# A change to a kernel

A Trainium2 kernel in raw Bass. Each change is traced through the code before it is run; then its result is given, and at the end why.

## The inputs

From the reference program:

~~~python
kernel_name = 'mk_hybrid_d1_jaxref_r4_f2c84c'
~~~

The reference program's inputs, by name, type and shape:

~~~text
L0_attn_a_X: float32 [4, 2048, 256]
L0_attn_a_q_proj: float32 [256, 256]
L0_attn_a_k_proj: float32 [256, 256]
L0_attn_a_v_proj: float32 [256, 256]
L0_attn_a_o_proj: float32 [256, 256]
L0_attn_b_W_k: float32 [256, 256]
L0_attn_b_W_v: float32 [256, 256]
L0_attn_b_W_c: float32 [256, 256]
L0_attn_b_leaky_key_beta: float32 [1, 16, 1, 1]
L0_attn_b_key_scale: float32 [1, 16, 1, 1]
L0_attn_b_v_coef: float32 [1, 16, 1, 1]
L0_attn_b_val_scale: float32 [1, 16, 1, 1]
L0_ffn_W_r: float32 [256, 256]
L0_ffn_W_k: float32 [256, 256]
L0_ffn_W_v: float32 [256, 256]
L0_ffn_mu_r: float32 [256]
L0_ffn_mu_k: float32 [256]
~~~

## The kernel

This version passes the check below. Parts that the changes do not touch are left out, as marked.

~~~python
from contextlib import ExitStack
import concourse.bass as bass
from concourse import mybir
F32 = mybir.dt.float32
BF16 = mybir.dt.bfloat16
I32 = mybir.dt.int32
ACT = mybir.ActivationFunctionType
ALU = mybir.AluOpType
AX_X = mybir.AxisListType.X
P = 128
B, S, D, H = 4, 2048, 256, 16
DK = D // H
KT = D // P
NT = S // P
CH = 512
NCH = S // CH
TB = CH // P
HG = 4
NHG = H // HG
HS = 32
EPS = 1e-5
NORM_EPS = 1e-10
SCALE = {"A": DK ** -0.5, "B": 1.0}
EXP_SCALING = 10.0
KEY_SCALE_MAX = 11.090339630053647
SAFE = 64.0
NEG = -1.0e30
FLOOR = -1.0e20
K_PART = (0, 1, 2, 0, 1, 0)
Q_PART = (0, 0, 0, 1, 1, 2)
PART_RUNS = ((0, 0, 0, 3), (0, 3, 0, 2), (0, 5, 0, 1), (1, 0, 0, 1), (1, 1, 0, 1), (1, 2, 0, 2), (1, 4, 1, 2))
assert all((K_PART, Q_PART)[_s][_r:_r + _n] == tuple(range(_p, _p + _n)) for _s, _r, _p, _n in PART_RUNS)
MROW = DK * len(K_PART)
KROWS = MROW + 3
RSQRT_MAGIC = 0x5F3759DF
WQ, WK, WV, WO, FR, FK, FV, BK, BV, BC = range(10)
# ... lines 37 to 50 left out
GB = 2
NS_BUF = 3
NP_BUF = 6
BANKS = score_banks()
GROUPS = [BANKS[0:1], BANKS[1:2]] + [BANKS[i:i + GB] for i in range(2, len(BANKS), GB)]
NG = len(GROUPS)
GROUP_END = [sum(len(grp) for grp in GROUPS[:g + 1]) for g in range(NG)]
BANK_AT = [(g, n) for g, grp in enumerate(GROUPS) for n in range(len(grp))]
DIAG = [[(g, grp[0][-1][5], len(grp[0])) for g, grp in enumerate(GROUPS) if grp[0][0][0] == qc and grp[0][0][1] >= TB * qc]
        for qc in range(NCH)]
DIAG_GROUPS = [g for groups in DIAG for g, _, _ in groups]
ND = len(DIAG_GROUPS)
# ... lines 63 to 76 left out
VALUE_SETS = value_sets()
LAST_GROUP = [max(BANK_AT[i][0] for st, _, _ in VALUE_SETS for i, u in st if u[0] == qc) for qc in range(NCH)]
TURN_GROUP = [g + 4 for g in LAST_GROUP]
LOADS = len(PART_RUNS) + 2
FIRST_LOADS = [LOADS] + [len(PART_RUNS)] * (NCH - 1)
assert NG % NS_BUF == 0 and 2 * NG % NP_BUF == 0
MAX_GB = 2
MAX_BUF = NS_BUF * GB // MAX_GB
assert MAX_GB == GB
MAX_PIECES = []
# ... lines 87 to 91 left out
NMP = len(MAX_PIECES)
FIRST_O = [LAST_GROUP[NCH - 2] + 6, LAST_GROUP[NCH - 2] + 9]
FIRST_PROJ = [LAST_GROUP[NCH - 2] + 12, LAST_GROUP[NCH - 2] + 14]
FIRST_LN = [LAST_GROUP[NCH - 2] + 24, LAST_GROUP[NCH - 2] + 27]
FIRST_BANK = 6 + NCH % 2
assert FIRST_LN[1] + 2 < NG
DVE_STEPS = 1024
def hybrid_kernel(nc, t, out):
    with ExitStack() as ctx:
        def sb(name, shape, dt=F32):
            return ctx.enter_context(nc.sbuf_tensor(name, shape, dt))
        def sem(name):
            return ctx.enter_context(nc.semaphore(name))
        part_d = {"A": nc.dram_tensor("part_a", (2, 3 * DK, H, S), BF16, kind="Internal").ap(),
                  "B": nc.dram_tensor("part_b", (1, 3 * DK, H, S), BF16, kind="Internal").ap()}
        rows_d = nc.dram_tensor("max_rows", (2, 3, HG * S), BF16, kind="Internal").ap()
# ... lines 108 to 111 left out
        o_tok = sb("o_tok", [P, NT, D])
# ... lines 113 to 117 left out
        ident = sb("ident", [P, P])
# ... lines 119 to 132 left out
        nw_v = sb("nw_v", [P, P])
# ... lines 134 to 148 left out
        def f32_view(ap):
            return ap.bitcast(F32)
        low = f32_view(stage[:, 0:2, :].rearrange("p a n -> p (a n)"))
        high = f32_view(stage[:, 2:4, :].rearrange("p a n -> p (a n)"))
        def low_buf(i):
            return low[:, i * 1024:(i + 1) * 1024]
        xnt = [low_buf(i).rearrange("p (t d) -> p t d", t=TB) for i in range(2)]
        x_r = low_buf(2).rearrange("p (k n) -> p k n", k=KT)
        first_oT = x_r
        x_k = low_buf(3).rearrange("p (k n) -> p k n", k=KT)
        k_act = low_buf(4).rearrange("p (k n) -> p k n", k=KT)
        r_gate = low_buf(5).rearrange("p (t d) -> p t d", t=TB)
        x_diff = low_buf(6).rearrange("p (k n) -> p k n", k=KT)
        xn3T = low_buf(7).rearrange("p (k n) -> p k n", k=KT)
        kT = high[:, 0:KT * S].rearrange("p (k n) -> p k n", k=KT)
        vT = high[:, KT * S:2 * KT * S].rearrange("p (k n) -> p k n", k=KT)
        w_nat = high[:, 0:10 * 512].rearrange("p (w m d) -> p w m d", w=10, m=KT)
        xnt_a = [o_tok[:, TB * i:TB * (i + 1), :] for i in range(2)]
        sq_k, sq_v = (o_tok[:, TB * i:TB * (i + 1), :].rearrange("p t d -> p (t d)") for i in range(2))
        kn_tok = o_tok[:, 2 * TB:3 * TB, :]
        v_mix = o_tok[:, 3 * TB:4 * TB, :].rearrange("p t d -> p (t d)").rearrange("p (k n) -> p k n", k=KT)
        pf = probs[:, :, :].rearrange("p a n -> p (a n)")
        parts = [pf[:, at:at + 768].bitcast(BF16).rearrange("p (r n) -> p r n", r=3) for at in (0, 768)]
        parts += [last_parts[:, i] for i in range(2)]
        oT = pf[:, 1536:2560].rearrange("p (k n) -> p k n", k=KT)
        v_diff = oT
        sq_b = [pf[:, 3072 + i * 256:3328 + i * 256].bitcast(BF16) for i in range(4)]
        rest = [pf[:, 4096 + i * CH:4096 + (i + 1) * CH] for i in range(2)]
        ps = ctx.enter_context(nc.psum_tensor("ps", [P, 8, CH], F32))
        def bank2(i):
            return ps[:, i:i + 2, :].rearrange("p a n -> p (a n)")
        def ffn_bank(p, c):
            return 6 if p == 1 and c + 1 < NCH else 2
        def tok_bank(bk0, tb):
            return ps[:, bk0 + tb // 2, (tb % 2) * D:(tb % 2 + 1) * D]
        s_w = [sem(f"weight_loaded{i}") for i in range(10)]
        s_par = sem("params_loaded")
        s_rows_set = sem("max_rows_set")
        s_rows = sem("max_rows_stored")
        s_ident = sem("identity_built")
        s_const = sem("constants_built")
        s_pool = sem("pool_step")
        s_wt_ps = sem("weight_transposed")
# ... lines 192 to 233 left out
        s_x2 = sem("ffn_residual")
        s_kb = sem("b_keys_in_psum")
        s_kraw = sem("b_keys_copied")
        s_vb = sem("b_values_in_psum")
        s_vraw = sem("b_values_copied")
        s_scan = sem("b_keys_decayed")
        s_vd = sem("b_value_difference")
        s_vm = sem("b_values_mixed")
        s_kt = sem("b_keys_token_major")
        s_vt = sem("b_values_token_major")
        s_sqk = sem("b_key_squares")
        s_sqv = sem("b_value_squares")
        s_kn = sem("b_keys_normed")
        s_vall = sem("b_values_normed")
        s_vtok = sem("b_values_in_place")
        s_vfac = sem("b_value_factors")
        s_knT = sem("b_keys_channel_major")
        s_hB = sem("b_key_high_part")
        s_r1B = sem("b_key_rest")
        s_midB = sem("b_key_mid_part")
        s_lowB = sem("b_key_low_part")
        s_partsB = [sem(f"b_key_stored{i}") for i in range(4)]
        s_out = [sem(f"out_stored{c}") for c in range(NCH)]
        s_held = sem("wait_passed")
        att = {}
        for a in "AB":
            att[a] = {n: sem(f"{n}_{a}") for n in (
                "kq0", "kq1", *(f"kq_first{c}" for c in range(NCH)), "scores", "probs", "p_free", "vst",
                "masked", "o_ev", "o_T", "o_free", "o_step", "mx_scores", "mx_used", "mx_col", "mx_T", "mx_step", "mx_row",
                "mx_dma")}
        def held(eng):
            eng.sem_inc(s_held, 1)
        def at_most(value, high):
            return nc.s_assert_within(value, 0, high, skip_runtime_bounds_check_because="the branch excludes the last pass")
        block = ctx.enter_context(nc.Block())
        @block.sync
        def _(sp):
# ... lines 271 to 290 left out
            def load_parts(a, u, hg, cols, done):
                for side, r, part, n in PART_RUNS:
                    src = part_d[a][(1 - side) if a == "A" else 0, part * DK:(part + n) * DK,
                                    bass.ds(hg * HG, HG), cols]
                    dst = stage[r * DK:(r + n) * DK, 2 * u + side, :].rearrange("e (j n) -> e j n", j=HG)[:, :, cols]
                    sp.dma_start(dst, src).then_inc(att[a][done], 16)
            def load_rows(a, u, done):
                for side in range(2):
                    sp.dma_start(stage[MROW:KROWS, 2 * u + side, :], rows_d[side]).then_inc(att[a][done], 16)
            def load_group(a, u, hg, inst):
                sp.wait_ge(att[a]["p_free"], (inst + 1) * NG)
                held(sp)
                load_parts(a, u, hg, slice(0, S), f"kq{u}")
                load_rows(a, u, f"kq{u}")
# ... lines 305 to 320 left out
            def attend(a, b):
                with sp.Fori(0, NHG // 2) as g:
                    inst = b * NHG + g * 2
                    maxima_rows(a, 0, g * 2, inst)
                    load_group(a, 1, g * 2 + 1, inst + 1)
                    maxima_rows(a, 1, g * 2 + 1, inst + 1)
                    with sp.If(g < NHG // 2 - 1):
                        load_group(a, 0, at_most(g * 2 + 2, NHG - 1), inst + 2)
            def store_part(a, side, m, i, c, done):
                for r in range(3):
                    sp.dma_start(part_d[a][side, r * DK:(r + 1) * DK, m * (H // KT):(m + 1) * (H // KT),
                                           c * CH:(c + 1) * CH].rearrange("e h n -> h e n"),
                                 parts[i][:, r, :]).then_inc(done, 16)
            def load_x(b, c):
                sp.dma_start(x_res[:, TB * c:TB * (c + 1), :],
                             x_d[bass.ds(b, 1), c].rearrange("o p t d -> (o p) t d")).then_inc(s_x[c], 16)
            with sp.Fori(0, B) as b:
                load_rows("A", 0, "kq_first0")
                for c in range(NCH):
                    for i in range(4):
                        sp.wait_ge(s_low, (b * NCH + c) * 4 + i + 1)
                        store_part("A", i % 2, i // 2, i, c, s_parts[i])
                        if i == (1 if c + 1 == NCH else 3):
                            for side in range(2):
                                sp.wait_ge(s_parts[side], (b * NCH + c + 1) * 48)
                            load_parts("A", 0, 0, slice(c * CH, (c + 1) * CH), f"kq_first{c}")
                for i in range(4):
# ... lines 348 to 378 left out
        def _(pool):
            steps = [0]
            def step(ins):
                steps[0] += 1
                ins.then_inc(s_pool, 1)
            def settle():
                pool.wait_ge(s_pool, steps[0])
            step(pool.memset(ident[:, :], 0.0))
# ... lines 387 to 423 left out
            def low_part(mid_ready, base, i, buf, done):
                pool.wait_ge(mid_ready, base + i + 1)
                pool.tensor_tensor(parts[buf][:, 2, :], rest[i % 2], parts[buf][:, 1, :],
                                   ALU.subtract).then_inc(done, 1)
            def attend(a, b, g):
                sm = att[a]
                for u in range(2):
                    inst = b * NHG + g * 2 + u
                    pool.wait_ge(sm["p_free"], (inst + 1) * NG)
                    held(pool)
                    for c in range(NCH):
                        pool.tensor_copy(
                            v_st[:, u, TB * c:TB * (c + 1), :, 0:DK],
                            v_all[:, TB * c:TB * (c + 1), bass.ds((g * 2 + u) * HG * DK, HG * DK)]
                            .rearrange("p t (j e) -> p t j e", j=HG)).then_inc(sm["vst"], 1)
            def mix(b, p):
                for c in range(NCH):
                    f = b * 2 * NCH + p * NCH + c
                    pool.wait_ge(s_lnC["ffn"], f + 1)
                    now, before = xnT[:, :, c * CH + 1:c * CH + 1 + CH], xnT[:, :, c * CH:c * CH + CH]
                    if c >= 1:
                        pool.wait_ge(s_xr, f)
                    for kt in range(KT):
                        pool.tensor_tensor(x_diff[:, kt, :], now[:, kt, :], before[:, kt, :],
                                           ALU.subtract).then_inc(s_diff, 1)
                    pool.wait_ge(s_relu, f + 1)
                    pool.tensor_tensor(k_act, k_act, k_act, ALU.mult).then_inc(s_kact, 1)
            with pool.Fori(0, B) as b:
                def low_keys(c):
                    for i in range(2):
                        low_part(s_midB, (b * NCH + c) * 2, i, 2 * (c % 2) + i, s_lowB)
# ... lines 455 to 474 left out
                for c in range(NCH):
# ... lines 476 to 481 left out
                    pool.tensor_tensor(v_chunk, v_chunk, v_fac[:, c % 2, :].unsqueeze(2)
                                       .to_broadcast([P, TB * H, DK]), ALU.mult).then_inc(s_vall, 1)
                    if c >= 1:
                        low_keys(c - 1)
# ... lines 486 to 492 left out
        def _(act):
            for i in range(10):
                act.wait_ge(s_wt_ps, i + 1)
                nc.scalar.copy(wT[:, i].rearrange("p k n -> p (k n)"), ps[:, i % 8, :]).then_inc(s_wt, 1)
            act.wait_ge(s_par, 6 * 16)
            nc.scalar.activation(head_col[:, 0:1], head_col[:, 0:1], ACT.Abs).then_inc(s_hp, 1)
# ... lines 499 to 502 left out
            def channel_major(dst, pair, ready, want, done):
                act.wait_ge(ready, want)
                nc.scalar.copy(dst, ps[:, pair:pair + 2, :]).then_inc(done, 1)
            def mid_part(rest_ready, base, i, buf, done):
                act.wait_ge(rest_ready, base + i + 1)
                nc.scalar.copy(parts[buf][:, 1, :], rest[i % 2]).then_inc(done, 1)
            def ln_copy(kind, n, pair, dst):
                channel_major(dst, pair, s_lnT[kind], n + 1, s_lnC[kind])
            def first_copy(b, p, gi):
                n = b * 2 + p
                f = n * NCH
                src = ps[:, FIRST_BANK, :]
                if gi == FIRST_O[0]:
                    act.wait_ge(s_first_oT, n + 1)
                    nc.scalar.copy(first_oT[:, 0, :], src).then_inc(s_first_oC, 1)
                elif gi == FIRST_O[1]:
                    act.wait_ge(s_oTp, f + 1)
                    nc.scalar.copy(first_oT[:, 1, :], src).then_inc(s_oTc, 1)
                elif gi == FIRST_LN[0]:
                    act.wait_ge(s_first_lnT, n + 1)
                    nc.scalar.copy(xnT[:, 0, 1:1 + CH], src).then_inc(s_first_lnC, 1)
                else:
                    act.wait_ge(s_lnT["ffn"], f + 1)
                    nc.scalar.copy(xnT[:, 1, 1:1 + CH], src).then_inc(s_lnC["ffn"], 1)
            def attend(a, b, g, left_used):
                sm = att[a]
# ... lines 529 to 532 left out
                            act.wait_ge(*left_used)
                        if gi in DIAG_GROUPS:
                            act.wait_ge(sm["masked"], inst * ND + DIAG_GROUPS.index(gi) + 1)
                        else:
                            act.wait_ge(sm["scores"], inst * NG + gi + 1)
                        act.wait_ge(sm["p_free"], P_FREE_0 + inst * NG + gi + 1 - NP_BUF)
                        w = len(grp) * CH
                        nc.scalar.activation(
                            probs[:, (u * NG + gi) % NP_BUF, 0:w],
                            ps[:, GB * (gi % NS_BUF):GB * (gi % NS_BUF) + len(grp), :].rearrange("p a n -> p (a n)"),
                            ACT.Exp, scale=SCALE[a]).then_inc(sm["probs"], 1)
                        if u == 1 and gi - 2 in FIRST_O + FIRST_LN:
                            with act.If(g > NHG // 2 - 2):
                                first_copy(b, "AB".index(a), gi - 2)
            def b_squares(b, c):
                act.wait_ge(s_kt, b * NCH + c + 1)
                nc.scalar.activation(sq_k, bank2(0), ACT.Square).then_inc(s_sqk, 1)
                act.wait_ge(s_vt, b * NCH + c + 1)
                nc.scalar.activation(sq_v, bank2(2), ACT.Square).then_inc(s_sqv, 1)
                nc.scalar.copy(v_all[:, TB * c:TB * (c + 1), :].rearrange("p t d -> p (t d)"),
                               bank2(2)).then_inc(s_vtok, 1)
            def mix(b, p):
                f0 = b * 2 * NCH + p * NCH
                e0 = b * NCH
                def o_copy(c):
                    channel_major(oT, 0, s_oTp, f0 + c + 1, s_oTc)
                def ffn_input(c):
                    ln_copy("ffn", f0 + c, 4, xnT[:, :, c * CH + 1:c * CH + 1 + CH])
                def b_inputs(c):
                    cols = slice(c * CH, (c + 1) * CH)
                    channel_major(vT[:, :, cols], 6, s_vb, e0 + c + 1, s_vraw)
                    channel_major(kT[:, :, cols], 4, s_kb, e0 + c + 1, s_kraw)
                for c in range(NCH):
                    f = f0 + c
                    if c + 1 < NCH:
                        o_copy(c + 1)
                    if p == 0 and c >= 1:
                        ffn_input(c)
                    if p == 0 and c + 1 == NCH:
                        b_inputs(c - 2)
                    act.wait_ge(s_kp, f + 1)
                    nc.scalar.activation(k_act, ps[:, 0:2, :], ACT.Relu).then_inc(s_relu, 1)
                    act.wait_ge(s_rp, f + 1)
                    if c >= 1:
                        act.wait_ge(s_x2, f)
                    nc.scalar.activation(r_gate.rearrange("p t d -> p (t d)"), bank2(6),
                                         ACT.Sigmoid).then_inc(s_sig, 1)
                    if p == 1 and c + 1 < NCH:
                        ffn_input(c + 1)
                    if p == 0 and c >= 1:
                        ln_copy("b", e0 + c - 1, 4, xn3T)
                        if c != NCH - 2:
                            b_inputs(c - 1)
                if p == 0:
                    b_squares(b, 0)
                    ln_copy("b", e0 + NCH - 1, 4, xn3T)
                    b_inputs(NCH - 1)
            with act.Fori(0, B) as b:
                ln_copy("a", b * NCH, 0, xnT[:, :, 1:1 + CH])
                for c in range(NCH):
# ... lines 593 to 607 left out
                    nc.scalar.copy(v_all[:, TB * c:TB * (c + 1), :].rearrange("p t d -> p (t d)"),
                                   bank2(2)).then_inc(s_vcopy, 1)
                for i in range(2):
                    act.wait_ge(s_parts[i], (b + 1) * NCH * 48)
# ... lines 612 to 615 left out
                for c in range(1, NCH + 2):
# ... lines 617 to 622 left out
                    if c <= NCH:
                        buf = 2 * ((c - 1) % 2)
                        for i in range(2):
                            act.wait_ge(s_knT, (e - 1) * 2 + i + 1)
                            if c >= 3:
                                act.wait_ge(s_partsB[buf + i], (b * 2 + (c - 1) // 2) * 48)
                            nc.scalar.copy(parts[buf + i][:, 0, :], ps[:, 4 + buf + i, :]).then_inc(s_hB, 1)
                for i in range(2):
                    act.wait_ge(s_partsB[i], (b + 1) * 96)
# ... lines 632 to 636 left out
        def _(pe):
# ... lines 638 to 658 left out
            def to_channels(bk, src):
                for kt in range(KT):
                    for tb in range(TB):
                        last = pe.transpose(ps[:, bk + kt, tb * P:(tb + 1) * P], src[:, tb, kt * P:(kt + 1) * P],
                                            ident[:, :])
                return last
            def to_tokens(bk, src):
                for tb in range(TB):
                    for kt in range(KT):
                        last = pe.transpose(tok_bank(bk, tb)[:, kt * P:(kt + 1) * P],
                                            src[:, kt, tb * P:(tb + 1) * P], ident[:, :])
                return last
            def project_channels(bk, w, m, src):
                for kt in range(KT):
                    last = pe.matmul(ps[:, bk, :], wT[:, w, kt, m * P:(m + 1) * P], src[:, kt, :],
                                     start=(kt == 0), stop=(kt == KT - 1))
                return last
            def project_tokens(bk, w, src):
                for tb in range(TB):
                    for kt in range(KT):
                        last = pe.matmul(tok_bank(bk, tb), src[:, kt, tb * P:(tb + 1) * P], wT[:, w, kt, :],
                                         start=(kt == 0), stop=(kt == KT - 1))
                return last
            def row_maxima(a, u, j, n, probs_before):
# ... lines 683 to 699 left out
                pe.wait_ge(sm["mx_col"], n + 1)
                pe.transpose(ps[0:NT, 6, 0:P], row_max[:, :], ident[:, :]).then_inc(sm["mx_T"], 1)
                pe.wait_ge(sm["mx_dma"], (n + 1) * 48)
            def first_chunk(b, p, inst, gi):
# ... lines 704 to 706 left out
                def turn_half(src, kt):
                    for tb in range(TB):
                        last = pe.transpose(o[:, tb * P:(tb + 1) * P], src[:, tb, kt * P:(kt + 1) * P], ident[:, :])
                    return last
                def project_half(half):
                    for i in range(TB // 2):
                        tb = half * (TB // 2) + i
                        for kt in range(KT):
                            last = pe.matmul(o[:, i * D:(i + 1) * D], first_oT[:, kt, tb * P:(tb + 1) * P],
                                             wT[:, WO if p == 0 else BC, kt, :], start=(kt == 0), stop=(kt == KT - 1))
                    return last
                if gi == FIRST_O[0]:
                    pe.wait_ge(att["AB"[p]]["o_free"], inst * NCH + NCH + 1)
                    turn_half(o_tok[:, 0:TB, :], 0).then_inc(s_first_oT, 1)
                elif gi == FIRST_O[1]:
                    pe.wait_ge(s_first_oC, n + 1)
                    turn_half(o_tok[:, 0:TB, :], 1).then_inc(s_oTp, 1)
                elif gi == FIRST_PROJ[0]:
                    pe.wait_ge(s_oTc, f + 1)
# ... lines 726 to 737 left out
                def first_there(c):
                    pe.wait_ge(sm[f"kq_first{c}"], (b + 1) * 16 * FIRST_LOADS[c])
# ... lines 740 to 792 left out
                def turn(inst, qc):
                    pe.wait_ge(sm["o_ev"], inst * NCH + qc + 1)
                    for tb in range(TB):
                        last = pe.transpose(ps[:, 6 + qc % 2, tb * P:(tb + 1) * P],
                                            o_ev[:, qc % 2, tb * P:(tb + 1) * P], ident[:, :])
                    last.then_inc(sm["o_T"], 1)
# ... lines 799 to 827 left out
                                    turn(inst, qc)
                            if u == 1 and gi in FIRST_O + FIRST_PROJ + FIRST_LN:
                                with pe.If(g > NHG // 2 - 2):
                                    first_chunk(b, "AB".index(a), inst, gi)
                            if gi == NS_BUF:
                                if u == 1:
                                    turn(inst - 1, NCH - 1)
                                else:
                                    with pe.If(g > 0):
                                        turn(inst - 1, NCH - 1)
                return lambda: turn(b * NHG + NHG - 1, NCH - 1)
            def b_tokens(b, c):
                e = b * NCH + c
                pe.wait_ge(s_scan, e + 1)
                if c >= 1:
                    pe.wait_ge(s_kn, e)
                to_tokens(0, kT[:, :, c * CH:(c + 1) * CH]).then_inc(s_kt, 1)
                pe.wait_ge(s_vm, e + 1)
                if c == 0:
                    pe.wait_ge(s_gated, b * 2 * NCH + NCH)
                else:
                    pe.wait_ge(s_vtok, e)
                to_tokens(2, v_mix).then_inc(s_vt, 1)
            def mix(b, p, last_turn):
                f0 = b * 2 * NCH + p * NCH
                e0 = b * NCH
                def o_turn(c):
                    pe.wait_ge(att["AB"[p]]["o_free"], ((b + 1) * NHG - 1) * NCH + c + 3)
                    to_channels(0, o_tok[:, TB * c:TB * (c + 1), :]).then_inc(s_oTp, 1)
                def o_project(c):
                    pe.wait_ge(s_oTc, f0 + c + 1)
                    if c == 1 or p == 1:
                        pe.wait_ge(s_res, f0 + c)
                    else:
                        pe.wait_ge(s_gated, f0 + c - 1)
                    project_tokens(2, WO if p == 0 else BC, oT).then_inc(s_oproj, 1)
                def ln_turn(c):
                    pe.wait_ge(s_ln["ffn"], f0 + c + 1)
                    if p == 0 and c + 1 == NCH:
                        pe.wait_ge(s_lnC["b"], e0 + c - 1)
                    elif p == 0 and c >= 2:
                        pe.wait_ge(s_kraw, e0 + c - 1)
                    to_channels(4, xnt[0]).then_inc(s_lnT["ffn"], 1)
                def hidden(c):
                    pe.wait_ge(s_xk, f0 + c + 1)
                    project_channels(0, FK, 0, x_k)
                    project_channels(1, FK, 1, x_k).then_inc(s_kp, 1)
                    pe.wait_ge(s_xr, f0 + c + 1)
                    if p == 0 and c >= 2:
                        pe.wait_ge(s_vraw, e0 + c - 1)
                    elif p == 1 and c >= 1:
                        pe.wait_ge(s_gated, f0 + c)
                    project_tokens(6, FR, x_r).then_inc(s_rp, 1)
                def ffn_out(c):
                    pe.wait_ge(s_kact, f0 + c + 1)
                    if ffn_bank(p, c) == 6:
                        pe.wait_ge(s_sig, f0 + c + 1)
                    elif c + 1 < NCH:
                        pe.wait_ge(s_res, f0 + c + 2)
                    elif p == 0:
                        pe.wait_ge(s_gated, f0 + c)
                    else:
                        pe.wait_ge(s_res, f0 + c + 1)
                    project_tokens(ffn_bank(p, c), FV, k_act).then_inc(s_fv, 1)
                def b_turn(c):
                    pe.wait_ge(s_ln["b"], e0 + c + 1)
                    if c + 2 >= NCH:
                        pe.wait_ge(s_kraw, e0 + c)
                    to_channels(4, xnt[1]).then_inc(s_lnT["b"], 1)
                def b_project(c):
                    pe.wait_ge(s_lnC["b"], e0 + c + 1)
                    if c + 1 < NCH:
                        pe.wait_ge(s_sig, f0 + c + 2)
                    else:
                        pe.wait_ge(s_vraw, e0 + c)
                    project_channels(6, BV, 0, xn3T)
                    project_channels(7, BV, 1, xn3T).then_inc(s_vb, 1)
                    if c == NCH - 3:
                        pe.wait_ge(s_lnC["ffn"], f0 + NCH)
                    project_channels(4, BK, 0, xn3T)
                    project_channels(5, BK, 1, xn3T).then_inc(s_kb, 1)
# ... lines 909 to 935 left out
            with pe.Fori(0, B) as b:
                def a_turn(c):
                    e = b * NCH + c
                    pe.wait_ge(s_ln["a"], e + 1)
                    if c == 1:
                        pe.wait_ge(s_r1, e * 4 - 3)
                    if c >= 2:
                        pe.wait_ge(s_nmax, e - 1)
                    to_channels(0, xnt_a[c % 2]).then_inc(s_lnT["a"], 1)
                a_turn(0)
                for c in range(NCH):
# ... lines 947 to 961 left out
                    else:
                        pe.wait_ge(s_nmax, e)
                    for side in range(2):
                        for kt in range(KT):
                            last = pe.matmul(ps[0:H, side, :], head_sel[:, kt, :], sq_b[2 * kt + side],
                                             start=(kt == 0), stop=(kt == KT - 1))
                    last.then_inc(s_nrm, 1)
                pe.wait_ge(s_flc, b + 1)
                held(pe)
                pe.matmul(ps[0:1, 0, 0:H], fl_col[:, :], ident[0:H, 0:H], start=True, stop=True).then_inc(s_flr, 1)
                pe.wait_ge(s_fl, b + 1)
                held(pe)
                pe.wait_ge(s_vcopy, (b + 1) * NCH)
                last_turn = attend("A", b)
                mix(b, 0, last_turn)
                for c in range(1, NCH + 1):
                    e = b * NCH + c
                    if c < NCH:
                        b_tokens(b, c)
                    pe.wait_ge(s_kn, e)
                    if c == 1:
                        pe.wait_ge(s_kraw, (b + 1) * NCH)
                    for kt in range(KT):
                        if c >= 3:
                            pe.wait_ge(s_r1B, (e - 3) * 2 + kt + 1)
                        bk = 4 + 2 * ((c - 1) % 2) + kt
                        for tb in range(TB):
                            last = pe.transpose(ps[:, bk, tb * P:(tb + 1) * P],
                                                kn_tok[:, tb, kt * P:(kt + 1) * P], ident[:, :])
                        last.then_inc(s_knT, 1)
                pe.wait_ge(s_vtok, (b + 1) * NCH)
                pe.wait_ge(s_r1B, (b + 1) * NCH * 2 - 2)
                last_turn = attend("B", b)
                mix(b, 1, last_turn)
        @block.vector
        def _(dve):
            for a in "AB":
                dve.sem_inc(att[a]["o_free"], 2)
            steps, base = [0], [0]
            def step(ins):
                steps[0] += 1
                ins.then_inc(s_dve, 1)
            def settle():
                dve.wait_ge(s_dve, base[0] + steps[0])
            def rsqrt(n):
                v, y, w = nw_v[:, 0:n], nw_y[:, 0:n], nw_u[:, 0:n]
                step(nc.vector.tensor_scalar(y.bitcast(I32), v.bitcast(I32), 1, None, ALU.arith_shift_right))
                settle()
                step(nc.vector.tensor_scalar(y.bitcast(I32), y.bitcast(I32), -1.0, float(RSQRT_MAGIC), ALU.mult,
                                             ALU.add))
                settle()
                for _ in range(3):
                    step(nc.vector.tensor_tensor(w, y, y, ALU.mult))
                    settle()
                    step(nc.vector.scalar_tensor_tensor(w, w, -0.5, v, ALU.mult, ALU.mult))
                    settle()
                    step(nc.vector.scalar_tensor_tensor(y, w, 1.5, y, ALU.add, ALU.mult))
                    settle()
            def layernorm(c, kind, n, dst, before):
                for tb in range(TB):
                    step(nc.vector.bn_stats(ln_st[:, tb, :], x_res[:, TB * c + tb, :]))
                settle()
# ... lines 1024 to 1037 left out
            def a_layernorm(b, c):
                dve.wait_ge(s_x[c], (b + 1) * 16)
                layernorm(c, "a", b * NCH + c, xnt_a[c % 2], 2 if c >= 2 else 0)
# ... lines 1041 to 1047 left out
            nc.vector.tensor_tensor(head_row[:, 2, :], head_row[:, 0, :], head_row[:, 0, :],
                                    ALU.mult).then_inc(s_hp, 1)
            dve.wait_ge(s_hp, 5)
            nc.vector.tensor_scalar(flags["B"][:, 0:H], head_row[:, 2, :], SAFE, None, ALU.is_gt)
# ... lines 1052 to 1062 left out
            with dve.Fori(0, B) as b:
                steps[0], base[0] = 0, b * DVE_STEPS + steps_before
                def split_rest(bk, buf, high_ready, base, i, done, low_done, low_before):
                    dve.wait_ge(high_ready, base + i + 1)
                    if low_before:
                        dve.wait_ge(low_done, base + i - 1)
                    nc.vector.tensor_tensor(rest[i % 2], ps[:, bk, :], parts[buf][:, 0, :],
                                            ALU.subtract).then_inc(done, 1)
                def row_maxima(a, n):
# ... lines 1072 to 1083 left out
                    mt = ps[0:NT, 6, 0:P]
                    nc.vector.tensor_scalar(m_part[0][:, :], mt, -1.0, None, ALU.mult).then_inc(sm["mx_step"], 1)
                    dve.wait_ge(sm["mx_step"], n * 3 + 1)
                    nc.vector.scalar_tensor_tensor(m_rest[:, :], mt, -1.0, m_part[0][:, :], ALU.mult,
# ... lines 1088 to 1093 left out
                def first_residual(p):
                    n = b * 2 + p
                    for half, (ready, want, done) in enumerate(((s_first_proj, n + 1, s_first_res),
                                                                (s_oproj, n * NCH + 1, s_res))):
                        res = x_res[:, half * (TB // 2):(half + 1) * (TB // 2), :].rearrange("p t d -> p (t d)")
                        dve.wait_ge(ready, want)
                        nc.vector.tensor_tensor(res, res, ps[:, FIRST_BANK, :], ALU.add).then_inc(done, 1)
                    dve.wait_ge(s_res, n * NCH + 1)
                    layernorm(0, "ffn", n * NCH, xnt[0], 0)
                    held(dve)
                def attend(a):
# ... lines 1105 to 1123 left out
                    def masks(hg, groups):
                        inst = b * NHG + hg
                        for gi, at, n in groups:
# ... lines 1127 to 1133 left out
                            else:
                                units = units.rearrange("p b (n w) -> p b n w", w=P)[:, :, 0:at // P + 1:at // P, :]
                                mask = mask_kq[a][:, :].unsqueeze(1).unsqueeze(1).to_broadcast([P, nb, n, P])
                            nc.vector.tensor_tensor(units, units, mask, ALU.add).then_inc(sm["masked"], 1)
                    def take(hg, qc):
                        inst = b * NHG + hg
                        dve.wait_ge(sm["p_free"], P_FREE_0 + inst * NG + LAST_GROUP[qc] + 1)
                        nc.vector.tensor_copy(o_ev[:, qc % 2, :], ps[:, 6 + qc % 2, :]).then_inc(sm["o_ev"], 1)
                    def normalise(hg, qc):
# ... lines 1143 to 1151 left out
                        nc.vector.tensor_tensor(
                            dst.rearrange("p t (j e) -> p t j e", j=HG), o[:, :, :, 0:DK],
                            rec[:, :, :].unsqueeze(3).to_broadcast([P, TB, HG, DK]),
                            ALU.mult).then_inc(sm["o_free"], 1)
                    def ahead(hg):
                        begin(hg)
                        masks(hg, DIAG[0][:NS_BUF])
# ... lines 1159 to 1182 left out
                def scan(c):
                    e = b * NCH + c
                    cols = slice(c * CH, (c + 1) * CH)
                    dve.wait_ge(s_kraw, e + 1)
                    if c >= 1:
                        dve.wait_ge(s_scan, e)
                    for kt in range(KT):
                        last = nc.vector.tensor_tensor_scan(
                            kT[:, kt, cols], decay[:, kt:kt + 1].to_broadcast([P, CH]), kT[:, kt, cols],
                            0.0 if c == 0 else kT[:, kt, c * CH - 1:c * CH], ALU.mult, ALU.add)
                    last.then_inc(s_scan, 1)
                def mix_values(c):
                    e = b * NCH + c
                    dve.wait_ge(s_vd, e + 1)
                    if c >= 1:
                        dve.wait_ge(s_vt, e)
                    n = CH if c + 1 < NCH else CH - 1
                    for kt in range(KT):
# ... lines 1201 to 1207 left out
                def mix(p):
                    f0 = b * 2 * NCH + p * NCH
                    def chunk(c):
                        return x_res[:, TB * c:TB * (c + 1), :].rearrange("p t d -> p (t d)")
                    def attention_residual(c):
                        dve.wait_ge(s_oproj, f0 + c + 1)
                        nc.vector.tensor_tensor(chunk(c), chunk(c), bank2(2), ALU.add).then_inc(s_res, 1)
                        dve.wait_ge(s_res, f0 + c + 1)
                        layernorm(c, "ffn", f0 + c, xnt[0], min(c, 1))
                    def token_shift(c):
                        f = f0 + c
                        before = xnT[:, :, c * CH:c * CH + CH]
                        if c >= 1:
                            dve.wait_ge(s_rp, f)
                        for kt in range(KT):
                            dve.wait_ge(s_diff, 2 * f + kt + 1)
                            last = nc.vector.scalar_tensor_tensor(x_k[:, kt, :], x_diff[:, kt, :], mu[:, 1, kt:kt + 1],
                                                                  before[:, kt, :], ALU.mult, ALU.add)
                        last.then_inc(s_xk, 1)
                        for kt in range(KT):
                            last = nc.vector.scalar_tensor_tensor(x_r[:, kt, :], x_diff[:, kt, :], mu[:, 0, kt:kt + 1],
                                                                  before[:, kt, :], ALU.mult, ALU.add)
                        last.then_inc(s_xr, 1)
                    def ffn_residual(c):
                        f = f0 + c
                        dve.wait_ge(s_fv, f + 1)
                        dve.wait_ge(s_sig, f + 1)
                        gate = r_gate.rearrange("p t d -> p (t d)")
                        nc.vector.tensor_tensor(gate, gate, bank2(ffn_bank(p, c)), ALU.mult).then_inc(s_gated, 1)
                        dve.wait_ge(s_gated, f + 1)
                        nc.vector.tensor_tensor(chunk(c), chunk(c), gate, ALU.add).then_inc(s_x2, 1)
                        dve.wait_ge(s_x2, f + 1)
                    def b_layernorm(c):
                        layernorm(c, "b", b * NCH + c, xnt[1], min(c, 1))
                    for c in range(NCH):
                        if p == 0 or c == 0:
                            token_shift(c)
                        if p == 0 and c >= 1:
                            b_layernorm(c - 1)
                        if c + 1 < NCH:
                            attention_residual(c + 1)
                            if p == 1:
                                token_shift(c + 1)
                        elif p == 0:
                            scan(0)
                            scan(1)
                            mix_values(0)
                        else:
                            now = steps[0]
                            held(dve)
                            with dve.If(b < B - 1):
                                for n in range(2):
                                    a_layernorm(b + 1, n)
                                held(dve)
                            with dve.Else():
                                dve.sem_inc(s_dve, steps[0] - now)
                        ffn_residual(c)
                    if p == 0:
                        b_layernorm(NCH - 1)
                for c in range(NCH):
# ... lines 1268 to 1272 left out
                    dve.wait_ge(s_nrm, e + 1)
                    nc.vector.tensor_reduce(n_max[:, :, c:c + 1], ps[0:H, 0:2, :], AX_X, ALU.max).then_inc(s_nmax, 1)
                dve.wait_ge(s_nmax, (b + 1) * NCH)
                step(nc.vector.tensor_reduce(n_top[:, :], n_max[:, :, :], AX_X, ALU.max))
                settle()
                step(nc.vector.tensor_tensor(fl_prod[:, :], n_top[:, 0:1], n_top[:, 1:2], ALU.mult))
                settle()
                nc.vector.tensor_scalar(fl_col[:, :], fl_prod[:, :], 1.1 * SCALE["A"] ** 2, SAFE * SAFE, ALU.mult,
                                        ALU.is_gt).then_inc(s_flc, 1)
                dve.wait_ge(s_flr, b + 1)
                nc.vector.tensor_copy(flags["A"][:, 0:H], ps[0:1, 0, 0:H])
                step(nc.vector.tensor_reduce(fl_any[:, :], ps[0:1, 0, 0:H].rearrange("o (g j) -> o g j", j=HG), AX_X,
                                             ALU.max))
                settle()
                held(dve)
                nc.vector.tensor_copy(flags["A"][:, H:H + NHG], fl_any[:, :]).then_inc(s_fl, 1)
                dve.wait_ge(s_fl, b + 1)
                held(dve)
                attend("A")
                mix(0)
                def norm(c):
                    e = b * NCH + c
                    nh = TB * H
                    for side, (ready, sq) in enumerate(((s_sqk, sq_k), (s_sqv, sq_v))):
                        dve.wait_ge(ready, e + 1)
                        step(nc.vector.tensor_reduce(nw_v[:, side * nh:(side + 1) * nh],
                                                     sq.rearrange("p (g e) -> p g e", e=DK), AX_X, ALU.add))
                    if c + 1 == NCH:
                        split_keys(c - 1)
                    settle()
                    step(nc.vector.tensor_scalar(nw_v[:, :], nw_v[:, :], 1.0e-30, None, ALU.max))
                    settle()
                    rsqrt(P)
                    step(nc.vector.tensor_tensor(nw_u[:, :], nw_v[:, :], nw_y[:, :], ALU.mult))
                    settle()
                    step(nc.vector.tensor_scalar(nw_u[:, :], nw_u[:, :], NORM_EPS, None, ALU.add))
                    settle()
                    step(nc.vector.reciprocal(nw_y[:, :], nw_u[:, :]))
                    settle()
                    key_fac = nw_y[:, 0:nh]
                    if c >= 2:
                        dve.wait_ge(s_vall, e - 1)
                    for side, dst in enumerate((key_fac, v_fac[:, c % 2, :])):
                        last = nc.vector.tensor_tensor(
                            dst.rearrange("p (t h) -> p t h", t=TB),
                            nw_y[:, side * nh:(side + 1) * nh].rearrange("p (t h) -> p t h", t=TB),
                            scale_row[:, side, :].unsqueeze(1).to_broadcast([P, TB, H]), ALU.mult)
                        if side == 0:
                            step(last)
                        else:
                            last.then_inc(s_vfac, 1)
                    settle()
                    if c >= 1:
                        dve.wait_ge(s_knT, 2 * e)
                    nc.vector.tensor_tensor(
                        kn_tok.rearrange("p t (h e) -> p (t h) e", e=DK), bank2(0).rearrange("p (g e) -> p g e", e=DK),
                        key_fac.unsqueeze(2).to_broadcast([P, nh, DK]), ALU.mult).then_inc(s_kn, 1)
                def split_keys(c):
                    e = b * NCH + c
                    buf = 2 * (c % 2)
                    for i in range(2):
                        split_rest(4 + buf + i, buf + i, s_hB, e * 2, i, s_r1B, s_lowB, low_before=(c >= 1))
                mix_values(1)
                for c in range(NCH):
                    norm(c)
                    if c + 2 < NCH:
                        scan(c + 2)
                    if 1 <= c < NCH - 1:
                        split_keys(c - 1)
                    if c + 2 < NCH:
                        mix_values(c + 2)
                split_keys(NCH - 1)
# ... lines 1345 to 1348 left out
_WEIGHTS = ["L0_attn_a_q_proj", "L0_attn_a_k_proj", "L0_attn_a_v_proj", "L0_attn_a_o_proj", "L0_ffn_W_r", "L0_ffn_W_k",
            "L0_ffn_W_v", "L0_attn_b_W_k", "L0_attn_b_W_v", "L0_attn_b_W_c"]
_OTHERS = {"X": "L0_attn_a_X", "beta": "L0_attn_b_leaky_key_beta", "key_scale": "L0_attn_b_key_scale",
           "v_coef": "L0_attn_b_v_coef", "val_scale": "L0_attn_b_val_scale", "mu_r": "L0_ffn_mu_r",
           "mu_k": "L0_ffn_mu_k"}
def kernel(**inputs):
# ... lines 1355 to 1360 left out
    for name in _WEIGHTS + list(_OTHERS.values()):
        a = _np.ascontiguousarray(inputs[name])
        arrays[f"in_{name}"] = a
        aps[name] = nc.dram_tensor(f"in_{name}", a.shape, _mybir.dt.from_np(a.dtype), kind="ExternalInput").ap()
    out = nc.dram_tensor("out_0", (B, S, D), F32, kind="ExternalOutput").ap()
# ... lines 1366 to 1371 left out
~~~

## The check

Each version is built for the chip and then run in the instruction-level simulator with its race detector on. The run must end, and the outputs must be finite and agree with the reference within bounds. A version can fail by a data race, a semaphore race, a deadlock, NaN or inf, wrong values, a read of memory that it has not written, or a refusal by the build. The simulator fills memory that was never written with NaN and refuses most reads of bytes that still belong to an earlier tile.

## Change 1, to the kernel above

~~~diff
--- before.py
+++ after.py
@@ -165,7 +165,6 @@
         w_nat = high[:, 0:10 * 512].rearrange("p (w m d) -> p w m d", w=10, m=KT)
         xnt_a = [o_tok[:, TB * i:TB * (i + 1), :] for i in range(2)]
         sq_k, sq_v = (o_tok[:, TB * i:TB * (i + 1), :].rearrange("p t d -> p (t d)") for i in range(2))
-        kn_tok = o_tok[:, 2 * TB:3 * TB, :]
         v_mix = o_tok[:, 3 * TB:4 * TB, :].rearrange("p t d -> p (t d)").rearrange("p (k n) -> p k n", k=KT)
         pf = probs[:, :, :].rearrange("p a n -> p (a n)")
         parts = [pf[:, at:at + 768].bitcast(BF16).rearrange("p (r n) -> p r n", r=3) for at in (0, 768)]
@@ -173,6 +172,8 @@
         oT = pf[:, 1536:2560].rearrange("p (k n) -> p k n", k=KT)
         v_diff = oT
         sq_b = [pf[:, 3072 + i * 256:3328 + i * 256].bitcast(BF16) for i in range(4)]
+        kn_tok = [o_tok[:, 2 * TB:3 * TB, :],
+                  pf[:, 3072:4096].rearrange("p (t d) -> p t d", t=TB)]
         rest = [pf[:, 4096 + i * CH:4096 + (i + 1) * CH] for i in range(2)]
         ps = ctx.enter_context(nc.psum_tensor("ps", [P, 8, CH], F32))
         def bank2(i):
@@ -246,6 +247,8 @@
         s_kn = sem("b_keys_normed")
         s_vall = sem("b_values_normed")
         s_vtok = sem("b_values_in_place")
+        s_ktok = sem("b_keys_in_place")
+        s_len = sem("b_lengths")
         s_vfac = sem("b_value_factors")
         s_knT = sem("b_keys_channel_major")
         s_hB = sem("b_key_high_part")
@@ -545,10 +548,16 @@
                             with act.If(g > NHG // 2 - 2):
                                 first_copy(b, "AB".index(a), gi - 2)
             def b_squares(b, c):
-                act.wait_ge(s_kt, b * NCH + c + 1)
+                e = b * NCH + c
+                if c >= 1:
+                    act.wait_ge(s_len, 2 * e)
+                act.wait_ge(s_kt, e + 1)
                 nc.scalar.activation(sq_k, bank2(0), ACT.Square).then_inc(s_sqk, 1)
-                act.wait_ge(s_vt, b * NCH + c + 1)
+                act.wait_ge(s_vt, e + 1)
                 nc.scalar.activation(sq_v, bank2(2), ACT.Square).then_inc(s_sqv, 1)
+                if c >= 2:
+                    act.wait_ge(s_knT, 2 * (e - 1))
+                nc.scalar.copy(kn_tok[c % 2].rearrange("p t d -> p (t d)"), bank2(0)).then_inc(s_ktok, 1)
                 nc.scalar.copy(v_all[:, TB * c:TB * (c + 1), :].rearrange("p t d -> p (t d)"),
                                bank2(2)).then_inc(s_vtok, 1)
             def mix(b, p):
@@ -840,7 +849,7 @@
                 e = b * NCH + c
                 pe.wait_ge(s_scan, e + 1)
                 if c >= 1:
-                    pe.wait_ge(s_kn, e)
+                    pe.wait_ge(s_ktok, e)
                 to_tokens(0, kT[:, :, c * CH:(c + 1) * CH]).then_inc(s_kt, 1)
                 pe.wait_ge(s_vm, e + 1)
                 if c == 0:
@@ -987,7 +996,7 @@
                         bk = 4 + 2 * ((c - 1) % 2) + kt
                         for tb in range(TB):
                             last = pe.transpose(ps[:, bk, tb * P:(tb + 1) * P],
-                                                kn_tok[:, tb, kt * P:(kt + 1) * P], ident[:, :])
+                                                kn_tok[(c - 1) % 2][:, tb, kt * P:(kt + 1) * P], ident[:, :])
                         last.then_inc(s_knT, 1)
                 pe.wait_ge(s_vtok, (b + 1) * NCH)
                 pe.wait_ge(s_r1B, (b + 1) * NCH * 2 - 2)
@@ -1295,11 +1304,12 @@
                     nh = TB * H
                     for side, (ready, sq) in enumerate(((s_sqk, sq_k), (s_sqv, sq_v))):
                         dve.wait_ge(ready, e + 1)
-                        step(nc.vector.tensor_reduce(nw_v[:, side * nh:(side + 1) * nh],
-                                                     sq.rearrange("p (g e) -> p g e", e=DK), AX_X, ALU.add))
+                        nc.vector.tensor_reduce(nw_v[:, side * nh:(side + 1) * nh],
+                                                sq.rearrange("p (g e) -> p g e", e=DK), AX_X,
+                                                ALU.add).then_inc(s_len, 1)
                     if c + 1 == NCH:
                         split_keys(c - 1)
-                    settle()
+                    dve.wait_ge(s_len, 2 * (e + 1))
                     step(nc.vector.tensor_scalar(nw_v[:, :], nw_v[:, :], 1.0e-30, None, ALU.max))
                     settle()
                     rsqrt(P)
@@ -1322,11 +1332,10 @@
                         else:
                             last.then_inc(s_vfac, 1)
                     settle()
-                    if c >= 1:
-                        dve.wait_ge(s_knT, 2 * e)
-                    nc.vector.tensor_tensor(
-                        kn_tok.rearrange("p t (h e) -> p (t h) e", e=DK), bank2(0).rearrange("p (g e) -> p g e", e=DK),
-                        key_fac.unsqueeze(2).to_broadcast([P, nh, DK]), ALU.mult).then_inc(s_kn, 1)
+                    dve.wait_ge(s_ktok, e + 1)
+                    keys = kn_tok[c % 2].rearrange("p t (h e) -> p (t h) e", e=DK)
+                    nc.vector.tensor_tensor(keys, keys, key_fac.unsqueeze(2).to_broadcast([P, nh, DK]),
+                                            ALU.mult).then_inc(s_kn, 1)
                 def split_keys(c):
                     e = b * NCH + c
                     buf = 2 * (c % 2)
~~~

### Trace

1. The hunks in order.
- `kn_tok` stops being one view of `o_tok[:, 8:12, :]`.
- It becomes a pair: that view, and `pf[:, 3072:4096]`, which is probs slot 3 and the bytes of `sq_b`.
- Semaphores `s_ktok` and `s_len` are new.
- ACT `b_squares` gains a wait on `s_len >= 2*e` (c >= 1), a wait on `s_knT >= 2*(e - 1)` (c >= 2), and a copy of banks 0-1 into `kn_tok[c % 2]` that increments `s_ktok`.
- PE `b_tokens` waits `s_ktok >= e` instead of `s_kn >= e`.
- The PE key transposes read `kn_tok[(c - 1) % 2]`.
- In DVE `norm`, both reductions increment `s_len` instead of `s_dve`, and the wait after them is on `s_len`.
- The DVE multiply loses `wait_ge(s_knT, 2 * e)` and works in place on the SBUF buffer after `s_ktok >= e + 1`.

2. Shapes and legality. `pf[:, 3072:4096]` has 1024 fp32 elements, and t=4 gives d=256. `rest` already reaches 4096+1024=5120, so the slice is in bounds. `p t (h e) -> p (t h) e` merges because t steps by 256 = 16*16. The ACT copy reads PSUM and writes SBUF, 1024 elements against 1024. The in-place multiply has two SBUF inputs that both start at partition 0. The fp32 transposes read fp32 as before. Two more semaphores stay under the 256 on the core, of which some are reserved: `att` takes 44, and the rest is about a hundred.

3. Does anything live in floats 3072 to 4096 while `kn_tok[1]` is used? `parts[0:2]` take 0-1536, `oT`/`v_diff` 1536-2560 and `rest` 4096-5120. `sq_b` is used for the `s_nrm` matmuls, which come before `attend("A")`. Probs slot 3 is used by both attentions. The first write of `kn_tok[1]` is the ACT copy in `b_squares(b, 1)`, after ACT's `mix(b, 0)`. That mix waited on `s_kp`, set by PE matmuls that follow PE's attention A. The Trainium skill says that MATMULs start and complete in program order, so the slot's readers are finished.

4. The other end is attention B's Exp into slot 3. The last reader of `kn_tok[1]` is the transpose of chunk 3, in PE iteration c=4. ACT iteration c=4 waits `s_knT >= (e - 1) * 2 + i + 1`; with b=0 that is 7 and 8, all the transposes. Only after its loop does ACT reach attention B. Those transposes also follow the DVE in-place write through `s_kn`. The reuse is ordered. In the next batch `sq_b` is written after attention B has consumed the slot.

5. `kn_tok[0]` is now written earlier, by ACT at c=0 inside `mix(b, 0)`. Could `o_tok` tiles 8-11 still hold attention output that PE has yet to turn? PE's `o_turn(2)` reads them and increments `s_oTp`. ACT has passed `o_copy(2)`, which waits `s_oTp >= f0 + 3`, before it leaves the chunk loop. `sq_k`, `sq_v` and `v_mix` occupy tiles 0-3, 4-7 and 12-15.

6. Rotation of `kn_tok` in batch 0.
- c=0 writes buffer 0 and c=1 writes buffer 1, with no `s_knT` wait needed.
- c=2 waits `s_knT >= 2`, the two transposes of chunk 0, then writes buffer 0.
- c=3 waits `s_knT >= 4`, chunk 1 done, then writes buffer 1.
- PE iterations 1, 2, 3, 4 read buffers 0, 1, 0, 1, the same chunks.
- In batch 1, e=6 at c=2 waits for 10 = 8+2, which is right. Chunk 2 of batch 0, the last user of buffer 0, was waited for by ACT already in batch 0.

The removed DVE wait protected the single buffer, and these waits replace it.

7. PSUM banks 0 and 1. PE's `to_tokens(0, ...)` for chunk c overwrites them after `s_ktok >= e`. Their readers are now ACT's Square and, two instructions later, ACT's copy. Does the copy's increment also cover the Square? The Trainium skill gives ScalarE a strict FIFO queue, and the file relies on an increment on the last of several instructions of one engine, as in `last.then_inc(s_xk, 1)`. The Square also increments `s_sqk`, but PE does not wait on that. After the change DVE no longer reads these banks here, so one reader engine is gone. For attention B, PE waits `s_vtok >= (b + 1) * NCH`; the `v_all` copy comes after the key copy on ACT, so banks 0-3 are free.

8. `sq_k` and `sq_v`. Previously ACT's Square of chunk c was held back by `s_kt`, behind PE's `s_kn`. That chain is gone. In its place ACT waits `s_len >= 2*e`: for c=1 it is 2, both reductions of chunk 0; for c=3 it is 6. Each norm adds two, so the count matches, also at b=1, c=1: 10 = 8+2. The wait stands before both Squares.

9. `nw_v` on DVE. The `tensor_scalar` on it waits `s_len >= 2 * (e + 1)`, both reductions of this chunk. The reductions overwrite `nw_v`, whose previous readers were all `step` instructions followed by `settle()`. Removing two `step` calls lowers the Python count `steps[0]` and the real increments alike. The end-of-loop padding of `s_dve` is left out.

10. In-place multiply: the bytes come from ACT under `s_ktok >= e + 1`, and `key_fac` is settled just before. PE reads after `s_kn >= e`. The value is the same product as before, from an fp32 copy, so the numbers do not move.

11. What else hung on `s_kn` in `b_tokens`? The bank 2-3 overwrite has its own `s_vtok >= e`, and FIFO order covers `sq_v`. `v_mix` is rewritten only after `s_vt`. `kT` is guarded by `s_scan`. Key banks 4-7 still follow the unchanged `s_kn` and `s_r1B` waits. `v_fac` keeps `s_vall`. Pool's waits before the value multiply are left out; the old `s_vfac` did not imply `s_vtok` either, so that dependence is not altered.

12. Is there a cycle? Trip c=1: PE waits `s_ktok >= 1`, given by ACT in mix. ACT `b_squares(1)` waits `s_len >= 2` from norm(0), then `s_kt` and `s_vt` from `b_tokens(1)`, whose `s_scan` and `s_vm` come from `scan(1)` and `mix_values(1)`, both before norm(0). Norm(1) then gets `s_ktok >= 2`.

Trip c=2: ACT needs `s_knT >= 2`, from PE iteration 1, which needs `s_kn >= 1` from norm(0). DVE's `mix_values(3)` sits after norm(1) and waits `s_vt >= 3` from `b_tokens(2)`, which needs `s_ktok >= 2` and `s_vtok >= 2`, both from `b_squares(1)`.

Trip c=3: norm(3) reduces, then `split_keys(2)` waits `s_hB`, which ACT gives in iteration 3 after `s_knT` 5 and 6. PE gives those after `s_kn >= 3` from norm(2). Besides `s_kt` and `s_vt` at 4, `b_squares(3)` needs only `s_knT >= 4` and `s_len >= 6`. Nothing points backward. The exact place of `b_squares` in ACT's loop is left out, but the new waits ask for events that ACT's preceding iteration already awaited or that norm(c-1) produces early.

13. Semaphore races: `s_len` is incremented only by DVE and `s_ktok` only by ACT, each in queue order, so no wait can be met by a different mixture of increments.

14. Weighing: no fault was found in the printed lines. The riskiest new access is ACT's write of `kn_tok[1]` into probs slot 3 and its reuse by attention B. `act.wait_ge(s_knT, (e - 1) * 2 + i + 1)` closes the end and the `s_kp` wait in ACT's mix closes the start. What remains is uncertainty about the omitted ACT and Pool lines. The forecast is that the check passes.

Verdict before the run: it passes the check (chance of passing: 90 in 100).

### Result

The version passed the check.

## Why change 1 passed

A near version failed with a data race:

~~~text
RaceCondition: Single-core race (core 0)
WRITE(o_tok) without proper synchronization with prior op WRITE(o_tok) which is DVE instruction #532, but this WRITE is only synchronized with DVE instructions through #511.
[cut]
~~~

From that version to this one:

~~~diff
--- before.py
+++ after.py
@@ -166,5 +166,4 @@
         xnt_a = [o_tok[:, TB * i:TB * (i + 1), :] for i in range(2)]
         sq_k, sq_v = (o_tok[:, TB * i:TB * (i + 1), :].rearrange("p t d -> p (t d)") for i in range(2))
-        kn_tok = o_tok[:, 2 * TB:4 * TB, :].rearrange("p (u t) d -> p u t d", u=2)
         v_mix = o_tok[:, 3 * TB:4 * TB, :].rearrange("p t d -> p (t d)").rearrange("p (k n) -> p k n", k=KT)
         pf = probs[:, :, :].rearrange("p a n -> p (a n)")
@@ -174,4 +173,6 @@
         v_diff = oT
         sq_b = [pf[:, 3072 + i * 256:3328 + i * 256].bitcast(BF16) for i in range(4)]
+        kn_tok = [o_tok[:, 2 * TB:3 * TB, :],
+                  pf[:, 3072:4096].rearrange("p (t d) -> p t d", t=TB)]
         rest = [pf[:, 4096 + i * CH:4096 + (i + 1) * CH] for i in range(2)]
         ps = ctx.enter_context(nc.psum_tensor("ps", [P, 8, CH], F32))
@@ -557,5 +558,5 @@
                 if c >= 2:
                     act.wait_ge(s_knT, 2 * (e - 1))
-                nc.scalar.copy(kn_tok[:, c % 2].rearrange("p t d -> p (t d)"), bank2(0)).then_inc(s_ktok, 1)
+                nc.scalar.copy(kn_tok[c % 2].rearrange("p t d -> p (t d)"), bank2(0)).then_inc(s_ktok, 1)
                 nc.scalar.copy(v_all[:, TB * c:TB * (c + 1), :].rearrange("p t d -> p (t d)"),
                                bank2(2)).then_inc(s_vtok, 1)
@@ -996,5 +997,5 @@
                         for tb in range(TB):
                             last = pe.transpose(ps[:, bk, tb * P:(tb + 1) * P],
-                                                kn_tok[:, (c - 1) % 2, tb, kt * P:(kt + 1) * P], ident[:, :])
+                                                kn_tok[(c - 1) % 2][:, tb, kt * P:(kt + 1) * P], ident[:, :])
                         last.then_inc(s_knT, 1)
                 pe.wait_ge(s_vtok, (b + 1) * NCH)
@@ -1333,5 +1334,5 @@
                     settle()
                     dve.wait_ge(s_ktok, e + 1)
-                    keys = kn_tok[:, c % 2].rearrange("p t (h e) -> p (t h) e", e=DK)
+                    keys = kn_tok[c % 2].rearrange("p t (h e) -> p (t h) e", e=DK)
                     nc.vector.tensor_tensor(keys, keys, key_fac.unsqueeze(2).to_broadcast([P, nh, DK]),
                                             ALU.mult).then_inc(s_kn, 1)
~~~

The second key buffer had to avoid memory that another engine still writes. In the passing version `kn_tok` keeps tiles 8 to 11 of `o_tok` and takes `pf[:, 3072:4096]`, floats no other view uses in the key phase.

The near version used `o_tok[:, 2 * TB:4 * TB, :]`, so buffer 1 was tiles 12 to 15, exactly `v_mix`. DVE writes `v_mix` in `mix_values`. `mix_values(2)` follows `norm(0)` and waits for `s_vt` at 2. ACT's chunk-1 copy into buffer 1 waits for `s_len`, `s_kt` and `s_vt` at 2, none of which follows `mix_values(2)`.

The message reports two writes to `o_tok`, the earlier being DVE instruction #532, with order only through #511. It does not name the later write; likely it is that ACT copy. The differing lines move only buffer 1, and that race is gone.

In slot 3, ACT reaches chunk 1 after its `s_kp` waits. The transposes are awaited by `act.wait_ge(s_knT, (e - 1) * 2 + i + 1)` before attention B.

The deciding rule comes from the code, and the message confirms it: a second buffer needs bytes whose other writers and readers its waits cover. Behaviour on a chip is not run.

The trace in hindsight. The forecast was right. Steps 3 to 6 decided it: they place buffer 1 in slot 3, set `v_mix` apart in tiles 12 to 15, and follow both buffers through the `s_knT` waits (2 and 4 in batch 0, 10 at chunk 2 of batch 1). Step 5 lists `v_mix` but does not say that it is the neighbour a plain extension of `o_tok` would hit, which is the near version's fault. Step 4's definition of `e` in ACT's loop and its remark on the next batch's `sq_b` write rest on left-out lines, as do step 11 on Pool and part of step 12 on where `b_squares` is called. For the simulator, the pass settles those doubts and the padding doubt in step 9.

To carry over. When a single buffer becomes two by taking a view of shared memory, list every other view over the new bytes and check that the new writer's waits follow each one's last write and read.
